# DLRM tower: embedding lookup, pairwise feature products, three-layer MLP

A Trainium2 kernel in raw Bass, and a series of changes to it. Each change is traced through the code, then its result is given.

The kernel handles 512 samples as four tiles of 128. Each sample has one dense row and 26 embedding rows. Seven tables are looked up by one-hot matmuls in four phases, with each table split into `tbl_hi` and `tbl_lo`; the other 19 rows arrive by indirect DMA and are transposed on the tensor engine into `ps_feat`, then copied to `feat_T`. For each tile `gram` multiplies features against features in `ps_gram`, `pick` moves the products into `pairs`, and 21 direct pairs come from multiply-reduce on the vector engine. `layer_1`, `layer_2` and `layer_3` then run the MLP, with `w1_pair` laid out to match `pairs`. Sync, gpsimd, tensor, vector and scalar blocks run separately and are ordered only by counted semaphores.

## The inputs

The reference program's inputs, by name, type and shape:

~~~text
r_dense_features: float32 [512, 128]
ids: int32 [512, 26]
tbl_0: float32 [125000, 128]
tbl_1: float32 [12500, 128]
tbl_2: float32 [12500, 128]
tbl_3: float32 [1250, 128]
tbl_4: float32 [1250, 128]
tbl_5: float32 [1250, 128]
tbl_6: float32 [1250, 128]
tbl_7: float32 [1250, 128]
tbl_8: float32 [1000, 128]
tbl_9: float32 [1000, 128]
tbl_10: float32 [12500, 128]
tbl_11: float32 [1250, 128]
tbl_12: float32 [12500, 128]
tbl_13: float32 [1000, 128]
tbl_14: float32 [12500, 128]
tbl_15: float32 [1000, 128]
tbl_16: float32 [1000, 128]
tbl_17: float32 [1000, 128]
tbl_18: float32 [12500, 128]
tbl_19: float32 [1000, 128]
tbl_20: float32 [12500, 128]
tbl_21: float32 [1000, 128]
tbl_22: float32 [12500, 128]
tbl_23: float32 [1250, 128]
tbl_24: float32 [1000, 128]
tbl_25: float32 [1250, 128]
W_top1: float32 [607, 512]
b_top1: float32 [512]
W_top2: float32 [512, 256]
b_top2: float32 [256]
W_top3: float32 [256, 1]
~~~

## The kernel

This version passes the check below.

~~~python
from contextlib import ExitStack
import concourse.bass as bass
from concourse import mybir
F32 = mybir.dt.float32
F32R = mybir.dt.float32r
I32 = mybir.dt.int32
ALU = mybir.AluOpType
ACT = mybir.ActivationFunctionType
P = 128
Q = 32
NSPARSE = 26
NF = NSPARSE + 1
NDIRECT = 7
NSLOT = NF - NDIRECT
GS = 4
GB = 8
HS = 2
ONEHOT = (9, 10, 14, 16, 17, 18, 20)
FETCH_RUNS = (((21, 22, 23, 24),), ((19,), (25, 26)), ((8, 11), (12, 13)), ((0, 1, 2, 3),), ((4, 5, 6, 7),),
              ((15,),))
GROUPS_AFTER_PHASE = ((0, 1), (2, 3), (4,), (5,))
GROUPS_AFTER = ((0,), (1, 2), (3,), (4,), (5,))
GROUPS_AFTER_LAST = ((), (0, 1), (2,), (3,), ())
LAST_GROUPS = (4, 5)
DIRECT_GROUP = 5
DIRECT_BETWEEN = 3
VEC_PHASE = 1
PADS = Q - NF
FETCH_GROUPS = tuple(tuple(n for run in group for n in run) for group in FETCH_RUNS)
FETCHED = tuple(n for group in FETCH_GROUPS for n in group if n > 0)
DIRECT = (0, *range(NSLOT + 1, NF))
DIRECT_PAIRS = tuple((i, j) for i in DIRECT for j in DIRECT if i < j)
def dlrm_tower(nc, dense, ids, ids_onehot, tables, w1, b1, w2, b2, w3, out):
    batch, _ = ids.shape
    nt = batch // P
    h1n = w1.shape[1]
    h2n = w2.shape[1]
    m1 = h1n // P
    m2 = h2n // P
    nc_pair = NSLOT // 4
    n_fg = len(FETCH_GROUPS)
    n_gb = P // GS // GB
    gram_rows = Q * (GS - 1) + NF
    n_direct = len(DIRECT_PAIRS)
    n_pairs = NF * (NF - 1) // 2
    direct_at = [(nc_pair - 1 - e // (4 * PADS), Q * (e // PADS % 4) + NF + e % PADS) for e in range(n_direct)]
    short = tables[ONEHOT[0] - 1].shape[0]
    n_full = short // P
    n_rest = short - n_full * P
    n_oc = n_full + 1
    nh = len(ONEHOT)
    n_phase = -(-nh // HS)
    n_products = 4
    n_stage, n_hi = 3, 2 * HS
    n_ring = n_oc + 4
    assert sorted(ONEHOT + FETCHED) == list(range(1, NF)) and n_rest > 0 and NSLOT % 4 == 0
    assert all(tables[n - 1].shape[0] == short for n in ONEHOT)
    assert all(n in FETCH_GROUPS[0] + FETCH_GROUPS[1] for n in DIRECT[1:]) and batch == 512
    assert n_direct == 4 * PADS + 1
    w1_loads = []
    row = P
    for c in range(nc_pair):
        w1_loads.append([c, slice(0, 3 * Q + 1, Q), row])
        row += 4
    direct_first = {(0, NSLOT + 1): row}
    row += NF - 1 - NSLOT
    for i in range(1, NSLOT + 1):
        p0 = Q * ((i - 1) % 4) + i + 1
        w1_loads.append([(i - 1) // 4, slice(p0, p0 + NF - 1 - i), row])
        row += NF - 1 - i
    direct_first[(NSLOT + 1, NSLOT + 2)] = row
    for e, pair in enumerate(DIRECT_PAIRS):
        c, p0 = direct_at[e]
        if pair in direct_first:
            row = direct_first[pair]
        if pair in direct_first or e % PADS == 0:
            w1_loads.append([c, slice(p0, p0 + 1), row])
        else:
            w1_loads[-1][1] = slice(w1_loads[-1][1].start, p0 + 1)
        row += 1
    with ExitStack() as ctx:
        def sb(name, shape, dt=F32):
            return ctx.enter_context(nc.sbuf_tensor(name, shape, dt))
        def ps(name, shape):
            return ctx.enter_context(nc.psum_tensor(name, shape, F32))
        def sem(name):
            return ctx.enter_context(nc.semaphore(name))
        idx = sb("idx", [P, nt * NSPARSE], I32)
        ident = sb("ident", [P, P])
        row_of = sb("row_of", [P, n_oc])
        ids_all = sb("ids_all", [P, 2, HS * batch], I32)
        onehot = sb("onehot", [P, n_ring, HS, batch], F32R)
        stage = sb("stage", [P, n_stage, n_oc * P])
        tbl_hi = sb("tbl_hi", [P, n_hi, n_oc * P], F32R)
        tbl_lo = sb("tbl_lo", [P, HS, n_oc * P], F32R)
        dense_sb = sb("dense_sb", [P, nt, P])
        rows = sb("rows", [P, 2, len(FETCHED), P])
        feat_T = sb("feat_T", [P, nt, P, Q])
        products = sb("products", [P, n_products, P])
        direct = sb("direct", [P, 2, P])
        pairs = sb("pairs", [P, 2, nc_pair, P])
        w1_pair = sb("w1_pair", [P, nc_pair, h1n])
        w1_dense = sb("w1_dense", [P, 2, h1n])
        w2_sb = sb("w2_sb", [P, m1, h2n])
        vec_rows = sb("vec_rows", [m1 + 2 * m2, P])
        vec_T = sb("vec_T", [P, m1 + 2 * m2])
        b1_sb = vec_T[:, 0:m1]
        b2_sb = vec_T[:, m1:m1 + m2]
        w3_sb = vec_T[:, m1 + m2:m1 + 2 * m2]
        h1_T = sb("h1_T", [P, m1, P])
        h2_T = sb("h2_T", [P, m2, P])
        y_sb = sb("y_sb", [P, nt])
        ps_feat = ps("ps_feat", [P, 2, 4, P])
        ps_gram = ps("ps_gram", [P, 2, GB, GS, Q])
        ps_onehot = ps_gram[:, :, :, :, :].rearrange("p v (h q) g i -> p v h (q g i)", h=HS)
        ps_h1 = ps("ps_h1", [P, m1, P])
        ps_h2 = ps("ps_h2", [P, 512])
        idx_in = sem("idx_in")
        ids_in = [sem(f"ids_in_{v}") for v in range(n_phase)]
        dense_in = sem("dense_in")
        table_in = [sem(f"table_in_{h}") for h in range(nh)]
        w1_in = sem("w1_in")
        wd_in = sem("wd_in")
        w2_in = sem("w2_in")
        vec_in = sem("vec_in")
        vec_tp = sem("vec_tp")
        vec_ready = sem("vec_ready")
        ident_zero = sem("ident_zero")
        ident_ready = sem("ident_ready")
        row_ready = sem("row_ready")
        stage_zero = sem("stage_zero")
        w1_zero = sem("w1_zero")
        pad_zero = sem("pad_zero")
        direct_zero = sem("direct_zero")
        wd_ready = sem("wd_ready")
        hi_ready = sem("hi_ready")
        lo_ready = sem("lo_ready")
        onehot_ready = sem("onehot_ready")
        onehot_used = sem("onehot_used")
        onehot_copied = sem("onehot_copied")
        rows_in = [[sem(f"rows_in_{t}_{k}") for k in range(n_fg)] for t in range(nt)]
        direct_mul = sem("direct_mul")
        direct_ready = sem("direct_ready")
        bank_full = [sem("bank0_full"), sem("bank1_full")]
        bank_copied = [sem("bank0_copied"), sem("bank1_copied")]
        gram_done = sem("gram_done")
        pairs_dve = sem("pairs_dve")
        pairs_act = sem("pairs_act")
        h1_mm = sem("h1_mm")
        h1_half = sem("h1_half")
        h1_ready = sem("h1_ready")
        h1_rest = sem("h1_rest")
        h2_mm = sem("h2_mm")
        h2_ready = sem("h2_ready")
        y_mm = sem("y_mm")
        y_ready = sem("y_ready")
        out_done = sem("out_done")
        def phase_tables(v):
            return min(HS, nh - HS * v)
        def fetched_count(k):
            return sum(n > 0 for n in FETCH_GROUPS[k])
        def rows_slot(n):
            return FETCHED.index(n)
        def row_of_sample(t, n):
            return dense_sb[:, t, :] if n == 0 else rows[:, t % 2, rows_slot(n), :]
        def bank_use(t, k):
            return len(range(k % 2, n_fg, 2)) * t + k // 2
        def copy_group(copy, t, k):
            at = 0
            for run in FETCH_RUNS[k]:
                step = run[1] - run[0] if len(run) > 1 else 1
                last = copy(feat_T[:, t, :, run[0]:run[-1] + 1:step].rearrange("d p n -> d n p"),
                            ps_feat[:, k % 2, at:at + len(run), :])
                at += len(run)
            return last
        def copy_onehot(copy, v, e):
            return copy(feat_T[:, :, :, ONEHOT[HS * v + e]],
                        ps_onehot[:, v % 2, e, :].rearrange("d (t p) -> d t p", p=P))
        def h1_at(t, m):
            if t == nt - 1 and m >= m1 // 2:
                return ps_feat[:, 0, m - m1 // 2, :]
            return ps_h1[:, m, :]
        def pick(copy, u, g, r):
            t, a = divmod(u, n_gb)
            src = ps_gram[Q * g:Q * g + NF, u % 2, :, g, r:NSLOT:4].rearrange("j q c -> j c q")
            p0 = GS * GB * a + g
            return copy(pairs[Q * r:Q * r + NF, t % 2, :, p0:p0 + GS * (GB - 1) + 1:GS], src)
        block = ctx.enter_context(nc.Block())
        @block.sync
        def _(sp):
            def load_ids(v):
                n = phase_tables(v) * batch
                sp.dma_start(ids_all[:, v % 2, 0:n], ids_onehot[:, HS * batch * v:HS * batch * v + n]
                             .to_broadcast([P, n])).then_inc(ids_in[v], 16)
            def load_w1(first, end):
                if first == 0:
                    sp.wait_ge(w1_zero, 1)
                for c, rows_at, row in w1_loads[first:end]:
                    n = len(range(rows_at.start, rows_at.stop, rows_at.step or 1))
                    sp.dma_start(w1_pair[rows_at, c, :], w1[row:row + n, :]).then_inc(w1_in, 16)
            sp.dma_start(idx[:, :], ids.rearrange("(p t) f -> p (t f)", t=nt)).then_inc(idx_in, 16)
            load_ids(0)
            sp.wait_ge(stage_zero, 1)
            for h, n in enumerate(ONEHOT):
                if h >= n_stage:
                    sp.wait_ge(lo_ready, h - n_stage + 1)
                tbl = tables[n - 1]
                sp.dma_start(stage[:, h % n_stage, 0:n_full * P],
                             tbl[0:n_full * P, :].rearrange("(p c) d -> p (c d)", p=P)).then_inc(table_in[h], 16)
                sp.dma_start(stage[0:n_rest, h % n_stage, n_full * P:],
                             tbl[n_full * P:, :]).then_inc(table_in[h], 16)
                if h == 1:
                    load_ids(1)
                    sp.dma_start(dense_sb[:, :, :], dense.rearrange("(p t) d -> p t d", t=nt)).then_inc(dense_in, 16)
                if h % HS == 1 and h // HS + 1 >= 2 and h // HS + 1 < n_phase:
                    v = h // HS + 1
                    sp.wait_ge(onehot_ready, n_oc * (v - 1))
                    load_ids(v)
                if h == n_stage:
                    sp.dma_start(vec_rows[0:m1, :], b1.rearrange("(m p) -> m p", p=P)).then_inc(vec_in, 16)
                    sp.dma_start(vec_rows[m1:m1 + m2, :], b2.rearrange("(m p) -> m p", p=P)).then_inc(vec_in, 16)
                    sp.dma_start(vec_rows[m1 + m2:, :], w3.rearrange("(m p) n -> m (p n)", p=P)).then_inc(vec_in, 16)
                    load_w1(0, len(w1_loads) // 2)
            load_w1(len(w1_loads) // 2, len(w1_loads))
            sp.dma_start(w1_dense[:, 0, :], w1[0:P, :]).then_inc(wd_in, 16)
            sp.dma_start(w1_dense[:, 1, :], w1[P + n_pairs:, :]).then_inc(wd_in, 16)
            sp.dma_start(w2_sb[:, :, :], w2.rearrange("(m p) n -> p m n", p=P)).then_inc(w2_in, 16)
            sp.wait_ge(y_ready, nt)
            sp.dma_start(out.rearrange("(p t) o -> p (t o)", t=nt), y_sb[:, :]).then_inc(out_done, 16)
            sp.wait_ge(out_done, 16)
        @block.gpsimd
        def _(pool):
            nc.gpsimd.iota(row_of[:, 0:n_full], [[1, n_full]], base=0, channel_multiplier=n_full,
                           allow_small_or_imprecise_dtypes=True).then_inc(row_ready, 1)
            nc.gpsimd.iota(row_of[:, n_full:n_oc], [[1, 1]], base=n_full * P, channel_multiplier=1,
                           allow_small_or_imprecise_dtypes=True).then_inc(row_ready, 1)
            nc.gpsimd.memset(ident[:, :], 0.0).then_inc(ident_zero, 1)
            pool.wait_ge(ident_zero, 1)
            nc.gpsimd.affine_select(out=ident[:, :], in_=ident[:, :], compare_op=ALU.not_equal, fill=1.0,
                                    base=0, pattern=[[-1, P]], channel_multiplier=1).then_inc(ident_ready, 1)
            pool.wait_ge(idx_in, 16)
            for t in range(nt):
                for k, group in enumerate(FETCH_GROUPS):
                    if t >= 2:
                        pool.wait_ge(bank_full[k % 2], bank_use(t - 2, k) + 1)
                    if t >= 2 and k == 0:
                        pool.wait_ge(direct_ready, n_direct * (t - 1))
                    for n in group:
                        if n == 0:
                            continue
                        c = t * NSPARSE + n - 1
                        pool.indirect_dma_start(
                            rows[:, t % 2, rows_slot(n), :], None, tables[n - 1][:, :],
                            bass.IndirectOffsetOnAxis(ap=idx[:, c:c + 1], axis=0),
                        ).then_inc(rows_in[t][k], 16)
        @block.tensor
        def _(pe):
            def lookup_onehot(v):
                if v >= 2:
                    pe.wait_ge(onehot_copied, v - 1)
                es = range(phase_tables(v))
                if v == 0:
                    steps = [(e, c) for e in es for c in range(n_oc)]
                else:
                    steps = [(e, c) for c in range(n_oc) for e in es]
                for part, n_slots, part_ready in ((tbl_hi, n_hi, hi_ready), (tbl_lo, HS, lo_ready)):
                    for e, c in steps:
                        h = HS * v + e
                        if c == 0:
                            pe.wait_ge(part_ready, h + 1)
                        if part is tbl_hi and e == 0:
                            pe.wait_ge(onehot_ready, n_oc * v + c + 1)
                        last = nc.tensor.matmul(
                            ps_onehot[:, v % 2, e, :], part[:, h % n_slots, c * P:(c + 1) * P],
                            onehot[:, (n_oc * v + c) % n_ring, e, :], start=(c == 0 and part is tbl_hi),
                            stop=(c == n_oc - 1 and part is tbl_lo))
                        if part is tbl_lo and e == len(es) - 1:
                            last.then_inc(onehot_used, 1)
            def transpose_group(t, k):
                if t == 0 and 0 in FETCH_GROUPS[k]:
                    pe.wait_ge(dense_in, 16)
                pe.wait_ge(rows_in[t][k], 16 * fetched_count(k))
                if bank_use(t, k):
                    pe.wait_ge(bank_copied[k % 2], bank_use(t, k))
                for at, n in enumerate(FETCH_GROUPS[k]):
                    last = nc.tensor.transpose(ps_feat[:, k % 2, at, :], row_of_sample(t, n), ident[:, :])
                if k == DIRECT_GROUP:
                    pe.wait_ge(direct_ready, n_direct * (t + 1))
                    for e in range(2):
                        last = nc.tensor.transpose(ps_feat[:, k % 2, 2 + e, :], direct[:, e, :], ident[:, :])
                last.then_inc(bank_full[k % 2], 1)
            def gram(t):
                for k in (n_fg - 2, n_fg - 1):
                    pe.wait_ge(bank_copied[k % 2], bank_use(t, k) + 1)
                if t == 0:
                    pe.wait_ge(pad_zero, 2)
                    pe.wait_ge(onehot_copied, n_phase)
                for a in range(n_gb):
                    u = t * n_gb + a
                    if u >= 2:
                        pe.wait_ge(pairs_dve, u - 1)
                        pe.wait_ge(pairs_act, u - 1)
                    for q in range(GB):
                        p0 = GS * (a * GB + q)
                        feats = feat_T[:, t, p0:p0 + GS, :]
                        last = nc.tensor.matmul(ps_gram[0:gram_rows, u % 2, q, :, 0:NSLOT],
                                                feats.rearrange("d g n -> d (g n)")[:, 0:gram_rows],
                                                feats[:, :, 1:NSLOT + 1], start=True, stop=True)
                    last.then_inc(gram_done, 1)
            def layer_1(t):
                if t == 0:
                    pe.wait_ge(w1_in, 16 * len(w1_loads))
                    pe.wait_ge(wd_ready, 1)
                else:
                    pe.wait_ge(h1_ready, t)
                for m in range(m1):
                    nc.tensor.matmul(h1_at(t, m), w1_dense[:, 0, m * P:(m + 1) * P], feat_T[:, t, :, 0],
                                     start=(m == 0 or (t == nt - 1 and m == m1 // 2)), stop=False,
                                     skip_group_check=True)
                groups = GROUPS_AFTER_LAST if t + 1 == nt - 1 else GROUPS_AFTER
                if t + 1 < nt:
                    for k in groups[0]:
                        transpose_group(t + 1, k)
                pe.wait_ge(pairs_dve, n_gb * (t + 1))
                pe.wait_ge(pairs_act, n_gb * (t + 1))
                for m in range(m1):
                    for c in range(nc_pair):
                        last = nc.tensor.matmul(h1_at(t, m), w1_pair[:, c, m * P:(m + 1) * P],
                                                pairs[:, t % 2, c, :], start=False, stop=(c == nc_pair - 1),
                                                skip_group_check=True)
                    if m == m1 - 1:
                        last.then_inc(h1_mm, 1)
                    elif t == nt - 1 and m == m1 // 2 - 1:
                        last.then_inc(h1_half, 1)
                    if m == 0 and 1 <= t < nt - 1:
                        layer_3(t - 1)
                    if t + 1 < nt:
                        for k in groups[m + 1]:
                            transpose_group(t + 1, k)
            def layer_2(t):
                if t == 0:
                    pe.wait_ge(w2_in, 16)
                    pe.wait_ge(vec_ready, 1)
                else:
                    pe.wait_ge(y_ready, t)
                pe.wait_ge(h1_ready, t + 1)
                for m in range(m2):
                    for c in range(m1):
                        if t == nt - 1 and m == 0 and c == m1 // 2:
                            pe.wait_ge(h1_rest, 1)
                        last = nc.tensor.matmul(ps_h2[:, m * P:(m + 1) * P], w2_sb[:, c, m * P:(m + 1) * P],
                                                h1_T[:, c, :], start=(c == 0), stop=(c == m1 - 1))
                last.then_inc(h2_mm, 1)
            def layer_3(t):
                pe.wait_ge(h2_ready, t + 1)
                for c in range(m2):
                    last = nc.tensor.matmul(ps_h2[:, h2n:h2n + 1], h2_T[:, c, :], w3_sb[:, c:c + 1],
                                            start=(c == 0), stop=(c == m2 - 1))
                last.then_inc(y_mm, 1)
            pe.wait_ge(ident_ready, 1)
            for v in range(n_phase):
                lookup_onehot(v)
                if v == VEC_PHASE:
                    pe.wait_ge(vec_in, 48)
                    nc.tensor.transpose(ps_h2[:, 0:m1 + 2 * m2], vec_rows[:, :],
                                        ident[0:m1 + 2 * m2, 0:m1 + 2 * m2]).then_inc(vec_tp, 1)
                for k in GROUPS_AFTER_PHASE[v]:
                    transpose_group(0, k)
            for t in range(nt):
                gram(t)
                if 1 <= t < nt - 1:
                    layer_2(t - 1)
                layer_1(t)
                if t == nt - 2:
                    transpose_group(nt - 1, LAST_GROUPS[0])
                    layer_2(t)
                    transpose_group(nt - 1, LAST_GROUPS[1])
                    layer_3(t)
            layer_2(nt - 1)
            layer_3(nt - 1)
        @block.vector
        def _(dve):
            def make_onehot(v, c):
                if c == 0:
                    dve.wait_ge(ids_in[v], 16)
                    if v == 0:
                        dve.wait_ge(row_ready, 2)
                u = n_oc * v + c
                if u >= n_ring:
                    dve.wait_ge(onehot_used, u - n_ring + 1)
                n = phase_tables(v) * batch
                nc.vector.tensor_scalar(onehot[:, u % n_ring, :, :].rearrange("p h b -> p (h b)")[:, 0:n],
                                        ids_all[:, v % 2, 0:n], row_of[:, c:c + 1], None,
                                        ALU.is_equal).then_inc(onehot_ready, 1)
            def direct_pairs(t, e0, e1):
                if e0 == 0:
                    for k in (0, 1):
                        dve.wait_ge(rows_in[t][k], 16 * fetched_count(k))
                    dve.wait_ge(dense_in, 16)
                for e in range(e0, e1):
                    i, j = DIRECT_PAIRS[e]
                    column = direct_at[e][1]
                    n = n_direct * t + e
                    if n >= n_products:
                        dve.wait_ge(direct_ready, n - n_products + 1)
                    nc.vector.tensor_tensor_reduce(
                        out=products[:, n % n_products, :], in0=row_of_sample(t, i),
                        in1=row_of_sample(t, j),
                        scale=1.0, scalar=0.0, op0=ALU.mult, op1=ALU.add,
                        accum_out=direct[:, e // (4 * PADS), column:column + 1]).then_inc(direct_ready, 1)
            def copy_bank0(t, groups):
                for k in groups:
                    if k % 2 == 0:
                        dve.wait_ge(bank_full[0], bank_use(t, k) + 1)
                        copy_group(nc.vector.tensor_copy, t, k).then_inc(bank_copied[0], 1)
            def relu_2(t):
                dve.wait_ge(h2_mm, t + 1)
                for m in range(m2):
                    last = nc.vector.tensor_scalar(h2_T[:, m, :], ps_h2[:, m * P:(m + 1) * P],
                                                   b2_sb[:, m:m + 1], 0.0, ALU.add, ALU.max)
                last.then_inc(h2_ready, 1)
            def copy_y(t):
                dve.wait_ge(y_mm, t + 1)
                nc.vector.tensor_copy(y_sb[:, t:t + 1], ps_h2[:, h2n:h2n + 1]).then_inc(y_ready, 1)
            nc.vector.memset(stage[:, :, n_full * P:], 0.0).then_inc(stage_zero, 1)
            nc.vector.memset(direct[:, :, :], 0.0).then_inc(direct_zero, 1)
            for v in range(n_phase):
                for c in range(n_oc):
                    make_onehot(v, c)
                for e in range(phase_tables(v)):
                    h = HS * v + e
                    dve.wait_ge(hi_ready, h + 1)
                    if v >= 1:
                        dve.wait_ge(onehot_used, n_oc * v)
                    nc.vector.tensor_tensor(tbl_lo[:, e, :], stage[:, h % n_stage, :],
                                            tbl_hi[:, h % n_hi, :].bitcast(F32),
                                            ALU.subtract).then_inc(lo_ready, 1)
                if v == VEC_PHASE + 1:
                    dve.wait_ge(vec_tp, 1)
                    nc.vector.tensor_copy(vec_T[:, :], ps_h2[:, 0:m1 + 2 * m2]).then_inc(vec_ready, 1)
            direct_pairs(0, 0, n_direct)
            dve.wait_ge(wd_in, 32)
            nc.vector.tensor_tensor(w1_dense[:, 0, :], w1_dense[:, 0, :], w1_dense[:, 1, :],
                                    ALU.add).then_inc(wd_ready, 1)
            for t in range(nt):
                for u in range(t * n_gb, (t + 1) * n_gb):
                    dve.wait_ge(gram_done, u + 1)
                    for g in range(GS // 2):
                        for r in range(4):
                            last = pick(nc.vector.tensor_copy, u, g, r)
                    last.then_inc(pairs_dve, 1)
                    if t + 1 < nt - 1:
                        e0 = DIRECT_BETWEEN * (u - t * n_gb)
                        direct_pairs(t + 1, e0, e0 + DIRECT_BETWEEN)
                if 1 <= t < nt - 1:
                    relu_2(t - 1)
                if t + 1 < nt - 1:
                    copy_bank0(t + 1, (0,))
                    if t >= 1:
                        copy_y(t - 1)
                    direct_pairs(t + 1, n_gb * DIRECT_BETWEEN, n_direct)
                    copy_bank0(t + 1, (2, 4))
                elif t + 1 == nt - 1:
                    direct_pairs(t + 1, 0, 8)
                    copy_y(t - 1)
                    copy_bank0(t + 1, (0,))
                    direct_pairs(t + 1, 8, 15)
                    copy_bank0(t + 1, (2,))
                    direct_pairs(t + 1, 15, n_direct)
                    copy_bank0(t + 1, (4,))
                if t == nt - 2:
                    relu_2(t)
                    copy_y(t)
            dve.wait_ge(h1_mm, nt)
            for m in range(m1 // 2, m1):
                last = nc.vector.tensor_scalar(h1_T[:, m, :], h1_at(nt - 1, m), b1_sb[:, m:m + 1], 0.0,
                                               ALU.add, ALU.max)
            last.then_inc(h1_rest, 1)
            relu_2(nt - 1)
            copy_y(nt - 1)
        @block.scalar
        def _(act):
            def copy_onehot_phase(v):
                act.wait_ge(onehot_used, n_oc * (v + 1))
                for e in range(phase_tables(v)):
                    last = copy_onehot(nc.scalar.copy, v, e)
                last.then_inc(onehot_copied, 1)
            def copy_banks(t, groups):
                for k in groups:
                    if k % 2 == 1 or t == 0:
                        act.wait_ge(bank_full[k % 2], bank_use(t, k) + 1)
                        if k == DIRECT_GROUP:
                            nc.scalar.copy(pairs[:, t % 2, nc_pair - 1, :], ps_feat[:, 1, 2, :])
                            nc.scalar.copy(pairs[0:Q, t % 2, nc_pair - 2, :], ps_feat[0:Q, 1, 3, :])
                        copy_group(nc.scalar.copy, t, k).then_inc(bank_copied[k % 2], 1)
            def relu_1(t):
                if t < nt - 1:
                    act.wait_ge(h1_mm, t + 1)
                else:
                    act.wait_ge(h1_half, 1)
                for m in range(m1 if t < nt - 1 else m1 // 2):
                    last = nc.scalar.activation(h1_T[:, m, :], ps_h1[:, m, :], ACT.Relu, bias=b1_sb[:, m:m + 1])
                last.then_inc(h1_ready, 1)
            act.wait_ge(direct_zero, 1)
            nc.scalar.copy(w1_pair[:, :, :].rearrange("p c n -> p (c n)"),
                           direct[:, 0, 0:1].to_broadcast([P, nc_pair * h1n])).then_inc(w1_zero, 1)
            for v in range(n_phase):
                for e in range(phase_tables(v)):
                    h = HS * v + e
                    act.wait_ge(table_in[h], 32)
                    if v >= 2:
                        act.wait_ge(onehot_used, n_oc * (v - 1))
                    nc.scalar.copy(tbl_hi[:, h % n_hi, :], stage[:, h % n_stage, :]).then_inc(hi_ready, 1)
                if v == 1:
                    nc.scalar.copy(feat_T[:, :, :, NF:Q].rearrange("d t p n -> d (t p) n"),
                                   direct[:, 0, 0:1].to_broadcast([P, nt * P * (Q - NF)])
                                   .rearrange("d (b n) -> d b n", n=Q - NF)).then_inc(pad_zero, 1)
                if v >= 1:
                    copy_onehot_phase(v - 1)
                    copy_banks(0, GROUPS_AFTER_PHASE[v - 1])
                if v == 1:
                    nc.scalar.copy(pairs[:, :, :, :].rearrange("p u c b -> p (u c b)"),
                                   direct[:, 0, 0:1].to_broadcast([P, 2 * nc_pair * P])).then_inc(pad_zero, 1)
            copy_onehot_phase(n_phase - 1)
            copy_banks(0, GROUPS_AFTER_PHASE[n_phase - 1])
            act.wait_ge(vec_ready, 1)
            for t in range(nt):
                for u in range(t * n_gb, (t + 1) * n_gb):
                    act.wait_ge(gram_done, u + 1)
                    for g in range(GS // 2, GS):
                        for r in range(4):
                            last = pick(nc.scalar.copy, u, g, r)
                    last.then_inc(pairs_act, 1)
                if t + 1 < nt - 1:
                    copy_banks(t + 1, range(n_fg))
                elif t + 1 == nt - 1:
                    copy_banks(t + 1, (k for k in range(n_fg) if k not in LAST_GROUPS))
                relu_1(t)
                if t + 1 == nt - 1:
                    copy_banks(t + 1, LAST_GROUPS)
TABLES = [f"tbl_{f}" for f in range(NSPARSE)]
INPUTS = ["r_dense_features", "ids"] + TABLES + ["W_top1", "b_top1", "W_top2", "b_top2", "W_top3"]
def kernel(**inputs):
    import numpy as np
    import concourse.bacc as bacc
    from concourse.bass_utils import run_bass_kernel_spmd
    nc = bacc.Bacc("TRN2", target_bir_lowering=False, num_devices=1)
    arrays, ap = {}, {}
    def give(name, a):
        a = np.ascontiguousarray(a)
        arrays[f"in_{name}"] = a
        ap[name] = nc.dram_tensor(f"in_{name}", a.shape, mybir.dt.from_np(a.dtype), kind="ExternalInput").ap()
    for name in INPUTS:
        give(name, inputs[name])
    ids = np.asarray(inputs["ids"])
    ids = ids.reshape(P, -1, NSPARSE)[:, :, [n - 1 for n in ONEHOT]]
    give("ids_onehot", ids.transpose(2, 1, 0).reshape(1, -1))
    out = nc.dram_tensor("out_y", (inputs["ids"].shape[0], 1), F32, kind="ExternalOutput").ap()
    dlrm_tower(nc, ap["r_dense_features"], ap["ids"], ap["ids_onehot"], [ap[n] for n in TABLES],
               ap["W_top1"], ap["b_top1"], ap["W_top2"], ap["b_top2"], ap["W_top3"], out)
    r = run_bass_kernel_spmd(nc, [arrays], core_ids=[0])
    return r.results[0]["out_y"]
~~~

## The check

Each version is built for the chip and then run in the instruction-level simulator with its race detector on. The run must end, and the outputs must be finite and agree with the reference within bounds. A version can fail by a data race (a PSUM bank conflict among them), a semaphore race, a deadlock, NaN or inf, wrong values, a read of memory that it has not written, or a refusal by the build. The simulator fills memory that was never written with NaN and refuses most reads of bytes that still belong to an earlier tile.

## Change 1, to the kernel above

~~~diff
--- before.py
+++ after.py
@@ -16,7 +16,8 @@
 GB = 8
 HS = 2
 ONEHOT = (9, 10, 14, 16, 17, 18, 20)
-FETCH_RUNS = (((21, 22, 23, 24),), ((19,), (25, 26)), ((8, 11), (12, 13)), ((0, 1, 2, 3),), ((4, 5, 6, 7),),
+POSITIONS = (*range(19), 20, 19, *range(21, NF))
+FETCH_RUNS = (((19, 21, 22, 23),), ((24, 25, 26),), ((8, 11), (12, 13)), ((0, 1, 2, 3),), ((4, 5, 6, 7),),
               ((15,),))
 GROUPS_AFTER_PHASE = ((0, 1), (2, 3), (4,), (5,))
 GROUPS_AFTER = ((0,), (1, 2), (3,), (4,), (5,))
@@ -24,7 +25,7 @@
 LAST_GROUPS = (4, 5)
 DIRECT_GROUP = 5
 DIRECT_BETWEEN = 3
-VEC_PHASE = 1
+VEC_PHASE = 2
 PADS = Q - NF
 FETCH_GROUPS = tuple(tuple(n for run in group for n in run) for group in FETCH_RUNS)
 FETCHED = tuple(n for group in FETCH_GROUPS for n in group if n > 0)
~~~

The change regroups the fetched features in FETCH_RUNS, putting 19 with 21, 22 and 23 and leaving 24 to 26 together, adds a POSITIONS tuple, and sets VEC_PHASE to 2. Two things are to be checked: whether the feat_T slice that copy_group forms for each run names exactly that run's columns, and whether the vec_tp wait under VEC_PHASE + 1 is reached before vec_ready is needed.

For the run (19, 21, 22, 23), `step = run[1] - run[0] if len(run) > 1 else 1` gives 2. The destination `feat_T[:, t, :, run[0]:run[-1] + 1:step]` is then 19:24:2, which selects columns 19, 21 and 23. That is three columns of 128 samples, and column 22 is missed. The source `ps_feat[:, k % 2, at:at + len(run), :]` spans four columns of 128. No printed line reads POSITIONS. The vector block stands before the scalar block, and its first call of `copy_group` is `copy_bank0(t + 1, (0,))` at t = 0, which takes this run. The copy's two operands differ in size, so the build cannot accept it.

The second place holds. Seven tables at HS = 2 make four phases, so VEC_PHASE + 1 = 3 exists. The transpose that raises `vec_tp` follows `lookup_onehot(2)`, whose one-hots and `tbl_lo` parts the vector engine makes before phase 3, and the `vec_rows` loads go out at h = 3. `vec_ready` is first awaited after the lookup phases. The uneven slice alone stops construction.

Verdict: the build refuses it.

Result: the version was refused by the build.

~~~text
AssertionError: tensor_copy free size mismatch: AP[0] has 384 elements per partition, AP[1] has 512 elements per partition
  line 382, in dlrm_tower: @block.vector
  line 459, in _: copy_bank0(t + 1, (0,))
  line 416, in copy_bank0: copy_group(nc.vector.tensor_copy, t, k).then_inc(bank_copied[0], 1)
  line 173, in copy_group: last = copy(feat_T[:, t, :, run[0]:run[-1] + 1:step].rearrange("d p n -> d n p"),
~~~

## Change 2, to the kernel above

This one passes the check and is taken as given; a later change starts from it.

~~~diff
--- before.py
+++ after.py
@@ -24,7 +24,7 @@
 LAST_GROUPS = (4, 5)
 DIRECT_GROUP = 5
 DIRECT_BETWEEN = 3
-VEC_PHASE = 1
+VEC_PHASE = 2
 PADS = Q - NF
 FETCH_GROUPS = tuple(tuple(n for run in group for n in run) for group in FETCH_RUNS)
 FETCHED = tuple(n for group in FETCH_GROUPS for n in group if n > 0)
@@ -51,8 +51,7 @@
     nh = len(ONEHOT)
     n_phase = -(-nh // HS)
     n_products = 4
-    n_stage, n_hi = 3, 2 * HS
-    n_ring = n_oc + 4
+    n_stage, n_parts = 4, 2 * HS
     assert sorted(ONEHOT + FETCHED) == list(range(1, NF)) and n_rest > 0 and NSLOT % 4 == 0
     assert all(tables[n - 1].shape[0] == short for n in ONEHOT)
     assert all(n in FETCH_GROUPS[0] + FETCH_GROUPS[1] for n in DIRECT[1:]) and batch == 512
@@ -89,10 +88,10 @@
         ident = sb("ident", [P, P])
         row_of = sb("row_of", [P, n_oc])
         ids_all = sb("ids_all", [P, 2, HS * batch], I32)
-        onehot = sb("onehot", [P, n_ring, HS, batch], F32R)
+        onehot = sb("onehot", [P, n_oc, HS, batch], F32R)
         stage = sb("stage", [P, n_stage, n_oc * P])
-        tbl_hi = sb("tbl_hi", [P, n_hi, n_oc * P], F32R)
-        tbl_lo = sb("tbl_lo", [P, HS, n_oc * P], F32R)
+        tbl_hi = sb("tbl_hi", [P, n_parts, n_oc * P], F32R)
+        tbl_lo = sb("tbl_lo", [P, n_parts, n_oc * P], F32R)
         dense_sb = sb("dense_sb", [P, nt, P])
         rows = sb("rows", [P, 2, len(FETCHED), P])
         feat_T = sb("feat_T", [P, nt, P, Q])
@@ -216,11 +215,11 @@
                     v = h // HS + 1
                     sp.wait_ge(onehot_ready, n_oc * (v - 1))
                     load_ids(v)
-                if h == n_stage:
-                    sp.dma_start(vec_rows[0:m1, :], b1.rearrange("(m p) -> m p", p=P)).then_inc(vec_in, 16)
-                    sp.dma_start(vec_rows[m1:m1 + m2, :], b2.rearrange("(m p) -> m p", p=P)).then_inc(vec_in, 16)
-                    sp.dma_start(vec_rows[m1 + m2:, :], w3.rearrange("(m p) n -> m (p n)", p=P)).then_inc(vec_in, 16)
+                if h == n_stage + 1:
                     load_w1(0, len(w1_loads) // 2)
+            sp.dma_start(vec_rows[0:m1, :], b1.rearrange("(m p) -> m p", p=P)).then_inc(vec_in, 16)
+            sp.dma_start(vec_rows[m1:m1 + m2, :], b2.rearrange("(m p) -> m p", p=P)).then_inc(vec_in, 16)
+            sp.dma_start(vec_rows[m1 + m2:, :], w3.rearrange("(m p) n -> m (p n)", p=P)).then_inc(vec_in, 16)
             load_w1(len(w1_loads) // 2, len(w1_loads))
             sp.dma_start(w1_dense[:, 0, :], w1[0:P, :]).then_inc(wd_in, 16)
             sp.dma_start(w1_dense[:, 1, :], w1[P + n_pairs:, :]).then_inc(wd_in, 16)
@@ -263,7 +262,7 @@
                     steps = [(e, c) for e in es for c in range(n_oc)]
                 else:
                     steps = [(e, c) for c in range(n_oc) for e in es]
-                for part, n_slots, part_ready in ((tbl_hi, n_hi, hi_ready), (tbl_lo, HS, lo_ready)):
+                for part, part_ready in ((tbl_hi, hi_ready), (tbl_lo, lo_ready)):
                     for e, c in steps:
                         h = HS * v + e
                         if c == 0:
@@ -271,8 +270,8 @@
                         if part is tbl_hi and e == 0:
                             pe.wait_ge(onehot_ready, n_oc * v + c + 1)
                         last = nc.tensor.matmul(
-                            ps_onehot[:, v % 2, e, :], part[:, h % n_slots, c * P:(c + 1) * P],
-                            onehot[:, (n_oc * v + c) % n_ring, e, :], start=(c == 0 and part is tbl_hi),
+                            ps_onehot[:, v % 2, e, :], part[:, h % n_parts, c * P:(c + 1) * P],
+                            onehot[:, c, e, :], start=(c == 0 and part is tbl_hi),
                             stop=(c == n_oc - 1 and part is tbl_lo))
                         if part is tbl_lo and e == len(es) - 1:
                             last.then_inc(onehot_used, 1)
@@ -283,7 +282,8 @@
                 if bank_use(t, k):
                     pe.wait_ge(bank_copied[k % 2], bank_use(t, k))
                 for at, n in enumerate(FETCH_GROUPS[k]):
-                    last = nc.tensor.transpose(ps_feat[:, k % 2, at, :], row_of_sample(t, n), ident[:, :])
+                    src = dense_sb[:, t, :] if n == 0 else rows[:, t % 2, rows_slot(n), :]
+                    last = nc.tensor.transpose(ps_feat[:, k % 2, at, :], src, ident[:, :])
                 if k == DIRECT_GROUP:
                     pe.wait_ge(direct_ready, n_direct * (t + 1))
                     for e in range(2):
@@ -385,11 +385,10 @@
                     dve.wait_ge(ids_in[v], 16)
                     if v == 0:
                         dve.wait_ge(row_ready, 2)
-                u = n_oc * v + c
-                if u >= n_ring:
-                    dve.wait_ge(onehot_used, u - n_ring + 1)
+                if v > 0:
+                    dve.wait_ge(onehot_used, n_oc * (v - 1) + c + 1)
                 n = phase_tables(v) * batch
-                nc.vector.tensor_scalar(onehot[:, u % n_ring, :, :].rearrange("p h b -> p (h b)")[:, 0:n],
+                nc.vector.tensor_scalar(onehot[:, c, :, :].rearrange("p h b -> p (h b)")[:, 0:n],
                                         ids_all[:, v % 2, 0:n], row_of[:, c:c + 1], None,
                                         ALU.is_equal).then_inc(onehot_ready, 1)
             def direct_pairs(t, e0, e1):
@@ -430,12 +429,12 @@
                 for e in range(phase_tables(v)):
                     h = HS * v + e
                     dve.wait_ge(hi_ready, h + 1)
-                    if v >= 1:
-                        dve.wait_ge(onehot_used, n_oc * v)
-                    nc.vector.tensor_tensor(tbl_lo[:, e, :], stage[:, h % n_stage, :],
-                                            tbl_hi[:, h % n_hi, :].bitcast(F32),
+                    if v >= 2:
+                        dve.wait_ge(onehot_used, n_oc * (v - 1))
+                    nc.vector.tensor_tensor(tbl_lo[:, h % n_parts, :], stage[:, h % n_stage, :],
+                                            tbl_hi[:, h % n_parts, :].bitcast(F32),
                                             ALU.subtract).then_inc(lo_ready, 1)
-                if v == VEC_PHASE + 1:
+                if v == VEC_PHASE:
                     dve.wait_ge(vec_tp, 1)
                     nc.vector.tensor_copy(vec_T[:, :], ps_h2[:, 0:m1 + 2 * m2]).then_inc(vec_ready, 1)
             direct_pairs(0, 0, n_direct)
@@ -510,7 +509,7 @@
                     act.wait_ge(table_in[h], 32)
                     if v >= 2:
                         act.wait_ge(onehot_used, n_oc * (v - 1))
-                    nc.scalar.copy(tbl_hi[:, h % n_hi, :], stage[:, h % n_stage, :]).then_inc(hi_ready, 1)
+                    nc.scalar.copy(tbl_hi[:, h % n_parts, :], stage[:, h % n_stage, :]).then_inc(hi_ready, 1)
                 if v == 1:
                     nc.scalar.copy(feat_T[:, :, :, NF:Q].rearrange("d t p n -> d (t p) n"),
                                    direct[:, 0, 0:1].to_broadcast([P, nt * P * (Q - NF)])
~~~

## Change 3, on top of change 2

~~~diff
--- before.py
+++ after.py
@@ -16,7 +16,8 @@
 GB = 8
 HS = 2
 ONEHOT = (9, 10, 14, 16, 17, 18, 20)
-FETCH_RUNS = (((21, 22, 23, 24),), ((19,), (25, 26)), ((8, 11), (12, 13)), ((0, 1, 2, 3),), ((4, 5, 6, 7),),
+POSITIONS = (*range(19), 20, 19, *range(21, NF))
+FETCH_RUNS = (((19, 21, 22, 23),), ((24, 25, 26),), ((8, 11), (12, 13)), ((0, 1, 2, 3),), ((4, 5, 6, 7),),
               ((15,),))
 GROUPS_AFTER_PHASE = ((0, 1), (2, 3), (4,), (5,))
 GROUPS_AFTER = ((0,), (1, 2), (3,), (4,), (5,))
@@ -28,8 +29,7 @@
 PADS = Q - NF
 FETCH_GROUPS = tuple(tuple(n for run in group for n in run) for group in FETCH_RUNS)
 FETCHED = tuple(n for group in FETCH_GROUPS for n in group if n > 0)
-DIRECT = (0, *range(NSLOT + 1, NF))
-DIRECT_PAIRS = tuple((i, j) for i in DIRECT for j in DIRECT if i < j)
+DIRECT_PAIRS = tuple((i, j) for i in POSITIONS[NSLOT:] for j in POSITIONS[NSLOT:] if i < j)
 def dlrm_tower(nc, dense, ids, ids_onehot, tables, w1, b1, w2, b2, w3, out):
     batch, _ = ids.shape
     nt = batch // P
@@ -54,29 +54,20 @@
     n_stage, n_parts = 4, 2 * HS
     assert sorted(ONEHOT + FETCHED) == list(range(1, NF)) and n_rest > 0 and NSLOT % 4 == 0
     assert all(tables[n - 1].shape[0] == short for n in ONEHOT)
-    assert all(n in FETCH_GROUPS[0] + FETCH_GROUPS[1] for n in DIRECT[1:]) and batch == 512
-    assert n_direct == 4 * PADS + 1
+    assert all(n in FETCH_GROUPS[0] + FETCH_GROUPS[1] for n in POSITIONS[NSLOT:]) and batch == 512
+    assert n_direct == 4 * PADS + 1 and POSITIONS[0] == 0
+    def weight_at(i, j):
+        if (i, j) in DIRECT_PAIRS:
+            return direct_at[DIRECT_PAIRS.index((i, j))]
+        slot, row = sorted((POSITIONS.index(i), POSITIONS.index(j)))
+        return slot // 4, Q * (slot % 4) + row
     w1_loads = []
-    row = P
-    for c in range(nc_pair):
-        w1_loads.append([c, slice(0, 3 * Q + 1, Q), row])
-        row += 4
-    direct_first = {(0, NSLOT + 1): row}
-    row += NF - 1 - NSLOT
-    for i in range(1, NSLOT + 1):
-        p0 = Q * ((i - 1) % 4) + i + 1
-        w1_loads.append([(i - 1) // 4, slice(p0, p0 + NF - 1 - i), row])
-        row += NF - 1 - i
-    direct_first[(NSLOT + 1, NSLOT + 2)] = row
-    for e, pair in enumerate(DIRECT_PAIRS):
-        c, p0 = direct_at[e]
-        if pair in direct_first:
-            row = direct_first[pair]
-        if pair in direct_first or e % PADS == 0:
-            w1_loads.append([c, slice(p0, p0 + 1), row])
+    for e, (i, j) in enumerate((i, j) for i in range(NF) for j in range(i + 1, NF)):
+        c, row = weight_at(i, j)
+        if w1_loads and [c, row] == [w1_loads[-1][0], w1_loads[-1][1] + w1_loads[-1][2]]:
+            w1_loads[-1][2] += 1
         else:
-            w1_loads[-1][1] = slice(w1_loads[-1][1].start, p0 + 1)
-        row += 1
+            w1_loads.append([c, row, 1, P + e])
     with ExitStack() as ctx:
         def sb(name, shape, dt=F32):
             return ctx.enter_context(nc.sbuf_tensor(name, shape, dt))
@@ -160,20 +151,20 @@
             return sum(n > 0 for n in FETCH_GROUPS[k])
         def rows_slot(n):
             return FETCHED.index(n)
-        def row_of_sample(t, n):
-            return dense_sb[:, t, :] if n == 0 else rows[:, t % 2, rows_slot(n), :]
         def bank_use(t, k):
             return len(range(k % 2, n_fg, 2)) * t + k // 2
         def copy_group(copy, t, k):
             at = 0
             for run in FETCH_RUNS[k]:
-                step = run[1] - run[0] if len(run) > 1 else 1
-                last = copy(feat_T[:, t, :, run[0]:run[-1] + 1:step].rearrange("d p n -> d n p"),
+                first = POSITIONS.index(run[0])
+                step = POSITIONS.index(run[1]) - first if len(run) > 1 else 1
+                last = copy(feat_T[:, t, :, first:first + step * (len(run) - 1) + 1:step]
+                            .rearrange("d p n -> d n p"),
                             ps_feat[:, k % 2, at:at + len(run), :])
                 at += len(run)
             return last
         def copy_onehot(copy, v, e):
-            return copy(feat_T[:, :, :, ONEHOT[HS * v + e]],
+            return copy(feat_T[:, :, :, POSITIONS.index(ONEHOT[HS * v + e])],
                         ps_onehot[:, v % 2, e, :].rearrange("d (t p) -> d t p", p=P))
         def h1_at(t, m):
             if t == nt - 1 and m >= m1 // 2:
@@ -194,9 +185,8 @@
             def load_w1(first, end):
                 if first == 0:
                     sp.wait_ge(w1_zero, 1)
-                for c, rows_at, row in w1_loads[first:end]:
-                    n = len(range(rows_at.start, rows_at.stop, rows_at.step or 1))
-                    sp.dma_start(w1_pair[rows_at, c, :], w1[row:row + n, :]).then_inc(w1_in, 16)
+                for c, p0, n, row in w1_loads[first:end]:
+                    sp.dma_start(w1_pair[p0:p0 + n, c, :], w1[row:row + n, :]).then_inc(w1_in, 16)
             sp.dma_start(idx[:, :], ids.rearrange("(p t) f -> p (t f)", t=nt)).then_inc(idx_in, 16)
             load_ids(0)
             sp.wait_ge(stage_zero, 1)
@@ -305,7 +295,7 @@
                         feats = feat_T[:, t, p0:p0 + GS, :]
                         last = nc.tensor.matmul(ps_gram[0:gram_rows, u % 2, q, :, 0:NSLOT],
                                                 feats.rearrange("d g n -> d (g n)")[:, 0:gram_rows],
-                                                feats[:, :, 1:NSLOT + 1], start=True, stop=True)
+                                                feats[:, :, 0:NSLOT], start=True, stop=True)
                     last.then_inc(gram_done, 1)
             def layer_1(t):
                 if t == 0:
@@ -395,7 +385,6 @@
                 if e0 == 0:
                     for k in (0, 1):
                         dve.wait_ge(rows_in[t][k], 16 * fetched_count(k))
-                    dve.wait_ge(dense_in, 16)
                 for e in range(e0, e1):
                     i, j = DIRECT_PAIRS[e]
                     column = direct_at[e][1]
@@ -403,8 +392,7 @@
                     if n >= n_products:
                         dve.wait_ge(direct_ready, n - n_products + 1)
                     nc.vector.tensor_tensor_reduce(
-                        out=products[:, n % n_products, :], in0=row_of_sample(t, i),
-                        in1=row_of_sample(t, j),
+                        out=products[:, n % n_products, :], in0=rows[:, t % 2, rows_slot(i), :], in1=rows[:, t % 2, rows_slot(j), :],
                         scale=1.0, scalar=0.0, op0=ALU.mult, op1=ALU.add,
                         accum_out=direct[:, e // (4 * PADS), column:column + 1]).then_inc(direct_ready, 1)
             def copy_bank0(t, groups):
~~~

The change orders feature columns by POSITIONS, makes the direct pairs those among features 19 and 21 to 26, shifts the gram's columns, and rebuilds w1_loads from weight_at. Two things are to be checked: whether w1_loads puts each pair's weight at one place in w1_pair where pairs holds its product, and whether copy_group and copy_onehot write every feature to its POSITIONS column of feat_T.

`gram` now multiplies against positions 0 to 19, and `pick` leaves position j times position 4c + r at partition 32r + j of chunk c. `weight_at` sorts a pair's two positions and returns chunk slot // 4, partition 32 * (slot % 4) + row, the same place. Pair (19, 20) has positions 20 and 19, so it lands at chunk 4, partition 116. Both positions reach 20 or more only for pairs among 19 and 21 to 26: these are the 21 direct pairs, placed by `direct_at` in rows 27 to 31 of a quadrant, above the 27 gram rows. Loads are enumerated in row order from P and merged only when chunk and partition continue. `w1_zero` clears all other weights.

In `copy_group` the run (19, 21, 22, 23) has `first` 20 and `step` 1, giving columns 20 to 23. Run (24, 25, 26) gives 24 to 26, and (8, 11) gives 8:12:3. `copy_onehot` sends feature 20 to column 19 and the other six to their own numbers. All 27 columns are written once. The direct products read only rows from groups 0 and 1, both awaited.

Verdict: it passes the check.

Result: the version passed the check.

## Change 4, on top of change 3

~~~diff
--- before.py
+++ after.py
@@ -191,12 +191,12 @@
             load_ids(0)
             sp.wait_ge(stage_zero, 1)
             for h, n in enumerate(ONEHOT):
-                if h >= n_stage:
-                    sp.wait_ge(lo_ready, h - n_stage + 1)
+                if h >= n_parts and h % HS == 0:
+                    sp.wait_ge(onehot_used, n_oc * (h // HS - 1))
                 tbl = tables[n - 1]
-                sp.dma_start(stage[:, h % n_stage, 0:n_full * P],
+                sp.dma_start(stage[:, h % n_parts, 0:n_full * P].bitcast(F32),
                              tbl[0:n_full * P, :].rearrange("(p c) d -> p (c d)", p=P)).then_inc(table_in[h], 16)
-                sp.dma_start(stage[0:n_rest, h % n_stage, n_full * P:],
+                sp.dma_start(stage[0:n_rest, h % n_parts, n_full * P:].bitcast(F32),
                              tbl[n_full * P:, :]).then_inc(table_in[h], 16)
                 if h == 1:
                     load_ids(1)
@@ -205,11 +205,11 @@
                     v = h // HS + 1
                     sp.wait_ge(onehot_ready, n_oc * (v - 1))
                     load_ids(v)
-                if h == n_stage + 1:
+                if h == n_parts - 1:
+                    sp.dma_start(vec_rows[0:m1, :], b1.rearrange("(m p) -> m p", p=P)).then_inc(vec_in, 16)
+                    sp.dma_start(vec_rows[m1:m1 + m2, :], b2.rearrange("(m p) -> m p", p=P)).then_inc(vec_in, 16)
+                    sp.dma_start(vec_rows[m1 + m2:, :], w3.rearrange("(m p) n -> m (p n)", p=P)).then_inc(vec_in, 16)
                     load_w1(0, len(w1_loads) // 2)
-            sp.dma_start(vec_rows[0:m1, :], b1.rearrange("(m p) -> m p", p=P)).then_inc(vec_in, 16)
-            sp.dma_start(vec_rows[m1:m1 + m2, :], b2.rearrange("(m p) -> m p", p=P)).then_inc(vec_in, 16)
-            sp.dma_start(vec_rows[m1 + m2:, :], w3.rearrange("(m p) n -> m (p n)", p=P)).then_inc(vec_in, 16)
             load_w1(len(w1_loads) // 2, len(w1_loads))
             sp.dma_start(w1_dense[:, 0, :], w1[0:P, :]).then_inc(wd_in, 16)
             sp.dma_start(w1_dense[:, 1, :], w1[P + n_pairs:, :]).then_inc(wd_in, 16)
~~~

The change makes the sync engine's table loads index stage by n_parts through a bitcast(F32) view, wait on onehot_used instead of lo_ready, and issue the vec_rows loads earlier. Two things are to be checked: whether the awaited onehot_used count implies that all reads of the stage slot being reloaded have finished, and whether every wait in the load loop can be met by loads already issued.

`n_parts` and `n_stage` are both 4, and `stage` is already F32, so the slot and bytes addressed by each load stay the same. At h = 4 the sync engine waits for `onehot_used` at n_oc, which covers slots 0 and 1; at h = 6 it waits for 2 * n_oc, which covers slot 2. Each phase gives n_oc increments on its `tbl_lo` matmuls, and the Trainium skill's TensorE page says matmuls complete in program order. Those matmuls waited for `lo_ready` at h + 1 for both tables of the phase, and each subtract behind it waited for `hi_ready`. So the scalar copy and the vector subtract, the only readers of a slot, have finished.

The wait at h = 4 needs phase 0: tables 0 and 1 and `load_ids(0)`, all issued. The wait at h = 6 needs phase 1: tables 2 and 3 and `load_ids(1)`, issued by h = 3. `onehot_ready` at n_oc and 2 * n_oc needs the same ids and phase 0 matmuls. The earlier `load_w1` needs `w1_zero`, raised by the scalar engine's first copy. No wait in the loop needs a load that has not yet been issued.

Verdict: it passes the check.

Result: the version passed the check.
